# A change to a kernel

A Trainium2 kernel in raw Bass. Each change is traced through the code before it is run; then its result is given, and at the end why.

## The inputs

From the reference program:

~~~python
kernel_name = 'mk_adj_preln_d4_adj_r2_cc9ec0'
~~~

The reference program's inputs, by name, type and shape:

~~~text
x: float32 [16, 512, 128]
adj: float32 [16, 512, 512]
nodemask: float32 [16, 512]
L0_gnn_fc_w: float32 [128, 1024]
L0_gnn_fc_b: float32 [1024]
L0_gnn_q_w: float32 [128, 1]
L0_gnn_q_b: float32 [1]
L0_gnn_k_w: float32 [128, 1]
L0_gnn_k_b: float32 [1]
L0_gnn_fp_w: float32 [1024, 128]
L0_gnn_fp_b: float32 [128]
L1_gnn_W_w: float32 [128, 128]
L1_gnn_W_b: float32 [128]
L1_gnn_A: float32 [128, 128]
L1_gnn_gate_w: float32 [1, 256]
L1_gnn_gate_b: float32 [1]
L2_gnn_weight: float32 [5, 128, 128]
L2_gnn_w_ih: float32 [384, 128]
L2_gnn_w_hh: float32 [384, 128]
L2_gnn_b_ih: float32 [384]
L2_gnn_b_hh: float32 [384]
L3_gnn_w_se: float32 [3, 128]
L3_gnn_b_se: float32 [3]
L3_gnn_conv1_w: float32 [128, 128, 1]
L3_gnn_bn1_g: float32 [128]
L3_gnn_bn1_b: float32 [128]
L3_gnn_bn1_m: float32 [128]
L3_gnn_bn1_v: float32 [128]
L3_gnn_conv2_w: float32 [128, 128, 17]
L3_gnn_bn2_g: float32 [128]
L3_gnn_bn2_b: float32 [128]
L3_gnn_bn2_m: float32 [128]
L3_gnn_bn2_v: float32 [128]
L3_gnn_w_msg: float32 [128, 128]
L3_gnn_b_msg: float32 [128]
L3_gnn_w_ih: float32 [384, 256]
L3_gnn_b_ih: float32 [384]
L3_gnn_w_hh: float32 [384, 128]
L3_gnn_b_hh: float32 [384]
~~~

## The kernel

This version passes the check below. Parts that the changes do not touch are left out, as marked.

~~~python
import numpy as np
import concourse.bass as bass
from concourse import mybir
from contextlib import ExitStack
F32 = mybir.dt.float32
F32R = mybir.dt.float32r
ALU = mybir.AluOpType
ACT = mybir.ActivationFunctionType
GRAPHS, NODES, DIM = 16, 512, 128
P = 128
TILES = NODES // P
SLOTS = 2
ROUNDS = GRAPHS // SLOTS
HEADS = 8
LAYERS2 = 5
TAPS = 17
PAD = TAPS // 2
EPS = 1e-5
# ... lines 19 to 29 left out
COLS = (["fcb%d" % h for h in range(HEADS)] + ["qw", "kw", "fpb", "Wb", "gateb", "qb", "kb",
        "bih2r", "bih2z", "bih2n", "bhh2r", "bhh2z", "bhh2n", "v1", "v2", "g1", "g2", "b1", "b2", "m1", "m2",
        "bih3r", "bih3z", "bih3n", "bhh3r", "bhh3z", "bhh3n", "gw1", "gw2",
        "se0", "se1", "se2", "se3", "se4", "bse", "e3", "e4"])
CI = {n: i for i, n in enumerate(COLS)}
DCOLS = ["rz2r", "rz2z", "hn2", "rz3r", "rz3z", "hn3", "s1", "s2", "sh1", "sh2", "gb", "bias2", "bias1", "qkw",
# ... lines 36 to 49 stand in the diff
    "hn_rows": 1, "rows_high": 1, "rows_low": 1, "agg_banked": 1, "agg_high": 1, "agg_low": 1,
    "hn_banked": 1, "r_banked": 1, "z_banked": 1, "in_banked": 1, "hn": 1, "r": 1, "z": 1, "cand_a": 1, "cand_b": 1,
    "cand": 1, "zh": 1, "z_rest": 1, "z_cand": 1, "h_new": 1, "h_new_high": 1, "h_new_low": 1,
# ... lines 53 to 57 left out
def build(nc, x, adj, adjt, nmask, c2w, wraw, prew, fcw, fpw, cols_d, rows_d, out):
    with ExitStack() as ctx:
# ... lines 60 to 63 left out
        SL = range(SLOTS)
# ... lines 65 to 70 left out
        ident = sb("ident", [P, P])
        cols = sb("cols", [P, len(COLS)])
# ... lines 73 to 75 left out
        ob = sb("ob", [P, DIM])
        rows = sb("rows", [1, 2, P])
        mhalf = sb("mhalf", [P, TILES])
# ... lines 79 to 87 left out
        F = [sb(f"F{s}", [P, 8, NODES]) for s in SL]
        G = [F[s][:, :, :].rearrange("p (t a) n -> p t (a n)", a=2) for s in SL]
        HS = [sb(f"HS{s}", [P, 2, NODES], F32R) for s in SL]
        R, tiles = [], []
# ... lines 92 to 97 left out
        C1, acc, Y = [], [], []
# ... lines 99 to 103 left out
        HT = [sb(f"HT{s}", [P, NODES]) for s in SL]
        hN = [sb(f"hN{s}", [P, NODES]) for s in SL]
        X = [sb(f"X{s}", [P, TILES, DIM]) for s in SL]
        xin = [sb(f"xin{s}", [P, TILES, DIM]) for s in SL]
# ... lines 108 to 110 left out
        bst = [sb(f"bst{s}", [P, TILES, 6]) for s in SL]
        mv = [sb(f"mv{s}", [P, TILES, 2]) for s in SL]
        var = [sb(f"var{s}", [P, TILES]) for s in SL]
        rstd = [sb(f"rstd{s}", [P, TILES]) for s in SL]
# ... lines 115 to 119 left out
        B = [ctx.enter_context(nc.psum_tensor(f"banks{s}", [P, 4, 512], F32)) for s in SL]
        S = {name: sem(name) for name in PER}
        loaded = {n: [sem(f"{n}_loaded{s}") for s in SL] for n in ("xin", "adjN", "adjT", "nmask")}
        x_free = [sem(f"x_free{s}") for s in SL]
# ... lines 124 to 131 left out
        def after(name, turn, s, k=None):
            n = PER[name]
            k = n if k is None else k
            return S[name], turn * (SLOTS * n) + (SLOTS * (k - 1) + s + 1 if name in ALTERNATING else s * n + k)
        def tile_out(turn, s, j):
            return after("pt_act", turn, s) if j == TILES - 1 else after("pt_dve", turn, s, j + 1)
        def col(name):
            return cols[:, CI[name]:CI[name] + 1]
        def dcol(name):
            return dcols[:, DI[name]:DI[name] + 1]
        def part(t):
            return slice(t * P, (t + 1) * P)
        stage = [F[s][:, :, :].rearrange("p t n -> p (t n)") for s in SL]
        HH = [HS[s][:, 0, :] for s in SL]
        HL = [HS[s][:, 1, :] for s in SL]
        tick_dve = sb("tick_dve", [P, 2 + TILES, SLOTS])
# ... lines 148 to 151 left out
        def _(sp):
            def load(dst, src, signal):
                sp.dma_start(dst, src).then_inc(signal, 16)
            def nodes(t, g):
                return t[bass.ds(g, 1), :, :].rearrange("g (t p) n -> p (g t) n", p=P)
# ... lines 157 to 164 left out
            sp.wait_ge(setup_dve, 2)
            for s in SL:
                load(xin[s][:, :, :], nodes(x, s), loaded["xin"][s])
                load(adjN[s][:, :, :], nodes(adj, s), loaded["adjN"][s])
                load(adjT[s][:, :, :], nodes(adjt, s), loaded["adjT"][s])
                load(nm[s][:, :], nmask[s, :, :], loaded["nmask"][s])
            def round_of(it, more):
# ... lines 172 to 181 stand in the diff
                    for s in SL:
                        sp.wait_ge(*after("residual", it * 4 + 2, s))
                        load(nm[s][:, :], nmask[bass.ds(it * SLOTS + (SLOTS + s), 1), :, :].rearrange("g p t -> p (g t)"),
                             loaded["nmask"][s])
                    for s in SL:
                        sp.wait_ge(*after("weights3", it, s))
                        load(adjT[s][:, :, :], nodes(adjt, it * SLOTS + (SLOTS + s)), loaded["adjT"][s])
                for s in SL:
                    sp.wait_ge(*after("residual", it * 4 + 3, s))
                    sp.dma_start(nodes(out, it * SLOTS + s), X[s][:, :, :]).then_inc(x_free[s], 16)
# ... lines 192 to 194 left out
            for s in SL:
                sp.wait_ge(x_free[s], 16 * (ROUNDS + 1))
        @block.gpsimd
        def _(pool):
            pool.memset(ident[:, :], 0.0).then_inc(ident_ready, 1)
# ... lines 200 to 206 left out
            pool.memset(neg5[:, 1, 4:5], -1.0).then_inc(setup_pool, 1)
            pool.wait_ge(setup_dve, 1)
# ... lines 209 to 226 stand in the diff
                    pool.tensor_tensor(SC[u % 3][:, t, :], SC[u % 3][:, t, :], RELU[:, t, :], ALU.add)\
                        .then_inc(S["lifted"], 1)
                for u in range(UNITS):
# ... lines 230 to 255 stand in the diff
                pe.matmul(dst, w[0], xs[0], start=start, stop=False)
                pe.matmul(dst, w[0], xs[1], start=False, stop=False)
                return pe.matmul(dst, w[1], xs[0], start=False, stop=stop)
            def W(name, j=0, n=DIM):
                a = WCOL[name] + j * DIM
                return WH[:, a:a + n], WLO[:, a:a + n]
# ... lines 262 to 273 left out
            pe.matmul(B[1][:, 0, 0:DIM], col("fpb").broadcast_to([P, P]), ident[:, :], start=False, stop=True)
            pre = U[0][:, 2:4, :].rearrange("p t n -> p (t n)")
            for layer, (b, bank) in enumerate(WI2_BANKS):
# ... lines 277 to 306 stand in the diff
                    return last
                def key_rows(u):
                    h, s = u // SLOTS, u % SLOTS
                    if h == 0:
                        pe.wait_ge(*after("qk", it, s))
                    else:
# ... lines 313 to 320 stand in the diff
                    for j in range(TILES):
                        if u < UNITS:
# ... lines 323 to 333 left out
                        if 1 <= u <= UNITS:
                            h, s = (u - 1) // SLOTS, (u - 1) % SLOTS
                            turn = it * HEADS + h
                            if j == 0:
                                if h < 2:
                                    pe.wait_ge(*after("g_act", it, s))
                                    pe.wait_ge(*after("g_dve", it, s))
# ... lines 341 to 344 left out
                            for k in range(TILES):
                                last = pe.matmul(B[s][:, 2 + h % 2, part(j)], PT[s][:, k, part(j)],
                                                 G[s][:, k, h * DIM:(h + 1) * DIM], start=(k == 0), stop=(k == TILES - 1))
# ... lines 348 to 354 stand in the diff
                    mm3(B[s][:, 1, :], W("Ww"), (HH[s], HL[s])).then_inc(S["h1_banked"], 1)
# ... lines 356 to 361 stand in the diff
                for t in range(TILES):
                    for s in SL:
                        if t == 0:
                            pe.wait_ge(*after("t1_low", it, s))
                        if t >= 2:
                            pe.wait_ge(*after("s_masked", it, s, t - 1))
                        mm3(B[s][:, t % 2, :], (R[s][:, 2, part(t)], R[s][:, 3, part(t)]),
                            (R[s][:, 0, :], R[s][:, 1, :])).then_inc(S["s_banked"], 1)
                for s in SL:
                    pe.wait_ge(*after("h1_scaled", it, s))
                    for t in range(TILES):
                        pe.wait_ge(*after("att", it, s, t + 1))
                        last = pe.matmul(B[s][:, 2, :], F[s][:, 1, part(t)], PT[s][:, t, :], start=(t == 0),
# ... lines 375 to 380 stand in the diff
                        .then_inc(S["gate_banked"], 1)
                for s in SL:
# ... lines 383 to 389 stand in the diff
                    turn = it * LAYERS2 + layer
# ... lines 391 to 397 stand in the diff
                            last = pe.transpose(B[s][:, 0, part(t)], HT[s][:, part(t)], ident[:, :])
                        last.then_inc(S["hn_rows"], 1)
                    if n >= 1:
                        mm3(B[o][:, 0, :], W("WI2", 3 * before + 1), agg_o, start=False).then_inc(S["z_banked"], 1)
                    if n < LAYERS2 * SLOTS:
                        if layer == 0:
                            pe.wait_ge(*after("h_low", it * 4 + 2, s))
                        else:
                            pe.wait_ge(*after("h_new_low", it * (LAYERS2 - 1) + layer - 1, s))
# ... lines 407 to 414 left out
                        mm3(B[s][:, 3, :], W("hh2", 2), h).then_inc(S["hn_banked"], 1)
                        mm3(B[s][:, 0, :], W("hh2", 1), h, stop=False)
                        pe.wait_ge(*after("agg_low", turn, s))
                        mm3(B[s][:, 2, :], W("WI2", 3 * layer), agg, start=False).then_inc(S["r_banked"], 1)
                        mm3(B[s][:, 1, :], W("WI2", 3 * layer + 2), agg).then_inc(S["in_banked"], 1)
                for s in SL:
# ... lines 421 to 437 stand in the diff
                    pe.matmul(B[s][0:5, 2, :], neg5[:, 1, :], F[s][0:5, 2, :], start=False, stop=True,
                              skip_group_check=True).then_inc(S["aug_banked"], 1)
                    pe.matmul(B[s][0:5, 0, :], neg5[:, 0, :], F[s][0:5, 2, :], start=False, stop=True)\
# ... lines 441 to 450 left out
                for s in SL:
# ... lines 452 to 455 left out
                    pe.wait_ge(*after("msg", it, s))
                    for t in range(TILES):
                        pe.wait_ge(*after("weights3", it, s, t + 1))
                        last = pe.matmul(B[s][:, 3, :], F[s][:, 7, part(t)], PT[s][:, t, :], start=(t == 0),
# ... lines 460 to 465 stand in the diff
                    mm3(B[s][:, 1, :], W("hh3", 1), h, stop=False)
                    pe.wait_ge(*after("xc_low", it, s))
                    mm3(B[s][:, 2, :], W("hh3", 2), h).then_inc(S["hn_banked"], 1)
                    mm3(B[s][:, 0, :], W("ih3c", 0), c, start=False, stop=False)
                    mm3(B[s][:, 1, :], W("ih3c", 1), c, start=False, stop=False)
                    pe.wait_ge(*after("nmp_low", it, s))
                    mm3(B[s][:, 0, :], W("ih3n", 0), n, start=False).then_inc(S["r_banked"], 1)
# ... lines 473 to 481 stand in the diff
            act.wait_ge(setup_dve, 3)
            act.activation(WH[:, 0:WFIRST], stage[0], ACT.Copy).then_inc(w_split, 1)
# ... lines 484 to 500 stand in the diff
                    if u >= 1:
# ... lines 502 to 512 left out
                def tile_copy(u, j):
# ... lines 514 to 518 left out
                    act.activation(PT[s][:, j, :], B[j % 2][:, 1, :], ACT.Copy).then_inc(S["pt_act"], 1)
                UNITS = HEADS * SLOTS
                for u in range(-1, UNITS + 1):
                    for t in range(TILES):
                        if u + 1 < UNITS:
                            relu(u + 1, t)
                        if 0 <= u < UNITS:
# ... lines 526 to 539 stand in the diff
                    act.activation(R[s][:, 2, :], B[s][:, 2, :], ACT.Copy).then_inc(S["t1_high"], 1)
# ... lines 541 to 545 left out
                for s in SL:
                    act.wait_ge(*after("hp_banked", it, s))
                    act.activation(F[s][:, 2, :], B[s][:, 2, :], ACT.Relu).then_inc(S["hp"], 1)
# ... lines 549 to 552 left out
                def gate_act(s, cell, signal, bank, tile, bias, func):
                    act.wait_ge(*after(signal + "_banked", cell, s))
                    act.activation(F[s][:, tile, :], B[s][:, bank, :], func, bias=dcol(bias), scale=0.5)\
                        .then_inc(S[signal], 1)
                def cand_act(s, cell, bias):
# ... lines 558 to 564 stand in the diff
                    turn, cell = it * LAYERS2 + layer, it * (LAYERS2 + 1) + layer
                    cell_o = it * (LAYERS2 + 1) + before
                    start, end = n < LAYERS2 * SLOTS, n >= 1
                    if start:
                        act.wait_ge(*after("hn_rows", turn, s))
                        act.activation(R[s][:, 0, :], B[s][:, 0, :], ACT.Copy).then_inc(S["rows_high"], 1)
# ... lines 571 to 573 left out
                    if start:
                        act.wait_ge(*after("agg_banked", turn, s))
                        act.activation(R[s][:, 2, :], B[s][:, 1, :], ACT.Copy).then_inc(S["agg_high"], 1)
                        gate_act(s, cell, "hn", 3, 2, "hn2", ACT.Identity)
                    if end and before < LAYERS2 - 1:
                        act.wait_ge(*after("h_new", cell_o, o))
                        act.activation(HH[o], HT[o][:, :], ACT.Copy).then_inc(S["h_new_high"], 1)
# ... lines 581 to 598 stand in the diff
                                   bias=dcols[0:5, DI["bias2"]:DI["bias2"] + 1]).then_inc(S["aug"], 1)
                    act.wait_ge(*after("aug_banked", it, s, 2))
                    act.activation(F[s][0:5, 1, :], B[s][0:5, 0, :], ACT.Identity,
                                   bias=dcols[0:5, DI["bias1"]:DI["bias1"] + 1]).then_inc(S["aug"], 1)
# ... lines 603 to 606 left out
                for s in SL:
                    act.wait_ge(*after("c2_scaled", it, s))
                    act.activation(F[s][:, 4, :], F[s][:, 3, :], ACT.Relu, bias=dcol("sh2")).then_inc(S["xc_high"], 1)
# ... lines 610 to 621 stand in the diff
                dve.memset(X[s][:, :, :], 0.0).then_inc(x_free[s], 16)
# ... lines 623 to 627 left out
            dve.tensor_scalar(d2("t1", 2), c2("v1", 2), EPS, None, ALU.add).then_inc(setup_dve, 1)
# ... lines 629 to 634 left out
            dve.tensor_scalar(se2[:, :], c2("se0", 5), 2.0, None, ALU.mult)
# ... lines 636 to 652 left out
            dve.tensor_tensor(d2("s1", 2), c2("g1", 2), d2("r1", 2), ALU.mult).then_inc(setup_dve, 1)
            dve.wait_ge(setup_dve, 5)
            dve.tensor_tensor(d2("t1", 2), c2("m1", 2), d2("s1", 2), ALU.mult).then_inc(setup_dve, 1)
            dve.wait_ge(w_split, 1)
            dve.tensor_tensor(WLO[:, 0:WFIRST], stage[0], WH[:, 0:WFIRST].bitcast(F32),
                              ALU.subtract).then_inc(w_split, 1)
# ... lines 659 to 661 left out
            dve.tensor_tensor(VQL[:, :], VQ[:, :], VQH[:, :].bitcast(F32), ALU.subtract).then_inc(setup_dve, 1)
# ... lines 663 to 706 stand in the diff
                        dve.wait_ge(*after("tanh0", it, s))
                        dve.wait_ge(*after("x_half", it, s))
# ... lines 709 to 713 left out
                    if layer == 2:
                        dve.wait_ge(loaded["nmask"][s], it * 16 + 16)
                        for t in range(TILES):
                            last = dve.scalar_tensor_tensor(X[s][:, t, :], y[:, t, :], nm[s][:, t:t + 1], X[s][:, t, :],
                                                            ALU.mult, ALU.add)
# ... lines 719 to 742 stand in the diff
                    if t == 0:
# ... lines 744 to 777 left out
                def add_head(u):
                    h, s = u // SLOTS, u % SLOTS
                    turn = it * HEADS + h
                    if h == 0:
                        dve.wait_ge(*after("acc_start", it, s))
# ... lines 783 to 786 left out
                    for t in range(TILES):
                        last = dve.scalar_tensor_tensor(acc[s][:, part(t)], B[s][:, 2 + h % 2, part(t)], rden[s][:, t:t + 1],
                                                        acc[s][:, part(t)], ALU.mult, ALU.add)
                    last.then_inc(S["o_added"], 1)
# ... lines 791 to 798 stand in the diff
                        denominators(u - 1)
                    if u + 1 < UNITS:
# ... lines 801 to 806 stand in the diff
                for s in SL:
                    dve.wait_ge(loaded["adjT"][s], it * 16 + 16)
                    dve.tensor_scalar(U[s][:, :, :], adjT[s][:, :, :], 0.0, NEG1, ALU.is_le, ALU.mult)\
# ... lines 810 to 816 stand in the diff
                    dve.tensor_tensor(R[s][:, 3, :], B[s][:, 2, :], R[s][:, 2, :].bitcast(F32), ALU.subtract)\
                        .then_inc(S["t1_low"], 1)
                for t in range(TILES):
                    for s in SL:
                        if t == 0:
                            dve.wait_ge(*after("mask1", it, s))
# ... lines 823 to 831 left out
                for s in SL:
# ... lines 833 to 835 left out
                    dve.wait_ge(*after("h1n_banked", it, s))
                    for t in range(TILES):
# ... lines 838 to 843 stand in the diff
                    dve.wait_ge(*after("gate", it, s))
# ... lines 845 to 853 left out
                def cand_a(s, cell):
                    dve.wait_ge(*after("hn", cell, s))
                    dve.wait_ge(*after("r", cell, s))
                    dve.scalar_tensor_tensor(F[s][:, 3, :], F[s][:, 0, :], 1.0, F[s][:, 2, :], ALU.add, ALU.mult)\
                        .then_inc(S["cand_a"], 1)
                def cand_b(s, cell, in_bank):
                    dve.wait_ge(*after("cand_a", cell, s))
# ... lines 861 to 880 left out
                for n in range(LAYERS2 * SLOTS + 1):
                    s, layer = n % SLOTS, n // SLOTS
                    o, before = (n - 1) % SLOTS, (n - 1) // SLOTS
                    turn, cell = it * LAYERS2 + layer, it * (LAYERS2 + 1) + layer
# ... lines 885 to 906 left out
                for s in SL:
                    dve.wait_ge(*after("c1_high", it, s))
# ... lines 909 to 915 stand in the diff
                    dve.tensor_tensor(R[s][:, 1, :], F[s][:, 4, :], R[s][:, 0, :].bitcast(F32), ALU.subtract)\
                        .then_inc(S["xc_low"], 1)
# ... lines 918 to 931 stand in the diff
    from concourse import mybir as _mybir
# ... lines 933 to 975 left out
~~~

## The check

Each version is built for the chip and then run in the instruction-level simulator with its race detector on. The run must end, and the outputs must be finite and agree with the reference within bounds. A version can fail by a data race, a semaphore race, a deadlock, NaN or inf, wrong values, a read of memory that it has not written, or a refusal by the build. The simulator fills memory that was never written with NaN and refuses most reads of bytes that still belong to an earlier tile.

## Change 1, to the kernel above

~~~diff
--- before.py
+++ after.py
@@ -36,14 +36,15 @@
          "t1", "t2", "r1", "r2", "tq"]
 DI = {n: i for i, n in enumerate(DCOLS)}
 PER = {
-    "stats": 1, "aggregated": 1, "variance": 1, "rstd": 1, "normed": 1, "h_banked": 1, "h_high": 2, "h_low": 1,
+    "stats": 1, "aggregated": 1, "variance": 1, "rstd": 1, "normed": 1, "h_banked": 1, "h_high": 1, "h_low": 1,
+    "h": 1,
     "y_banked": 1, "residual": 1,
     "mask0": 1, "qk_banked": 1, "qk": 1, "q99": 1, "g_banked": 8, "g_act": 4, "g_dve": 4,
     "kb_banked": 1, "masked": 4, "relu": 4, "lifted": 4, "kmax_q": 1, "neg_max": 1, "exp_bias": 1, "exped": 4,
     "pt_banked": 4, "pt_dve": 3, "pt_act": 1,
     "rden": 1, "o_banked": 1, "o_added": 1,
     "acc_start": 1, "x_half": 1, "tanh0": 1,
-    "mask1": 1, "h1_banked": 1, "h1_high": 2, "h1_low": 1, "t1_banked": 1, "t1_high": 1, "t1_low": 1, "h1n_banked": 1,
+    "mask1": 1, "h1_banked": 1, "h1_high": 1, "h1": 1, "h1_low": 1, "t1_banked": 1, "t1_high": 1, "t1_low": 1, "h1n_banked": 1,
     "s_banked": 4, "s_masked": 4, "s_negmax": 4, "s_exped": 4, "att": 4, "rden1": 1, "h1_scaled": 1, "hp_banked": 1,
     "hp": 1, "gate_banked": 1, "gate": 1, "h_less_hp": 1, "gate_e": 1, "y1": 1,
     "adjacency": 1,
@@ -172,10 +173,10 @@
                 for s in SL:
                     sp.wait_ge(*after("masked", it * HEADS + HEADS - 1, s))
                     load(adjN[s][:, :, :], nodes(adj, it * SLOTS + s), loaded["adjN"][s])
+                for s in SL:
+                    sp.wait_ge(*after("x_half", it, s))
+                    load(xin[s][:, :, :], nodes(x, it * SLOTS + ((SLOTS if more else 0) + s)), loaded["xin"][s])
                 if more:
-                    for s in SL:
-                        sp.wait_ge(*after("x_half", it, s))
-                        load(xin[s][:, :, :], nodes(x, it * SLOTS + (SLOTS + s)), loaded["xin"][s])
                     for s in SL:
                         sp.wait_ge(*after("adjacency", it, s))
                         load(adjN[s][:, :, :], nodes(adj, it * SLOTS + (SLOTS + s)), loaded["adjN"][s])
@@ -209,18 +210,20 @@
             pool.tensor_tensor(dcols[:, DI["r1"]:DI["r1"] + 2], dcols[:, DI["t1"]:DI["t1"] + 2], mhalf[:, 0:2],
                                ALU.pow).then_inc(setup_pool, 1)
             UNITS = HEADS * SLOTS
+            def rstd_of(s, turn):
+                pool.wait_ge(*after("variance", turn, s))
+                pool.tensor_tensor(rstd[s][:, :], var[s][:, :], mhalf[:, :], ALU.pow).then_inc(S["rstd"], 1)
+            for s in SL:
+                rstd_of(s, 0)
             with pool.Fori(0, ROUNDS) as it:
-                def rstd_of(s, layer):
-                    turn = it * 4 + layer
-                    pool.wait_ge(*after("variance", turn, s))
-                    pool.tensor_tensor(rstd[s][:, :], var[s][:, :], mhalf[:, :], ALU.pow).then_inc(S["rstd"], 1)
-                for s in SL:
-                    rstd_of(s, 0)
                 for s in SL:
                     pool.wait_ge(loaded["adjN"][s], it * 32 + 16)
                     pool.tensor_tensor(tick_pool[:, s:s + 1], mhalf[:, 0:1], mhalf[:, 0:1], ALU.add)
                     pool.tensor_scalar(adjN[s][:, :, :], adjN[s][:, :, :], -1.0, -NEG0, ALU.add, ALU.mult)\
                         .then_inc(S["mask0"], 1)
+                def whole(s, turn):
+                    pool.wait_ge(*after("h_low", it * 4 + turn + 1, s))
+                    pool.tensor_tensor(HT[s][:, :], HH[s].bitcast(F32), HL[s].bitcast(F32), ALU.add).then_inc(S["h"], 1)
                 def lift(u, t):
                     turn = it * HEADS + u // SLOTS
                     pool.wait_ge(*after("relu", turn, u % SLOTS, t + 1))
@@ -230,26 +233,36 @@
                     for t in range(TILES):
                         lift(u, t)
                 for s in SL:
-                    rstd_of(s, 1)
+                    rstd_of(s, it * 4 + 1)
+                for s in SL:
+                    whole(s, 0)
+                for s in SL:
+                    pool.wait_ge(*after("h1_low", it, s))
+                    pool.tensor_tensor(F[s][:, 0, :], R[s][:, 0, :].bitcast(F32), R[s][:, 1, :].bitcast(F32), ALU.add)\
+                        .then_inc(S["h1"], 1)
                 for t in range(TILES):
                     for s in SL:
                         pool.wait_ge(*after("s_exped", it, s, t + 1))
                         pool.tensor_tensor(PT[s][:, t, :], U[s][:, t, :], adjT[s][:, t, :], ALU.mult)\
                             .then_inc(S["att"], 1)
                 for s in SL:
-                    rstd_of(s, 2)
+                    rstd_of(s, it * 4 + 2)
                 for layer in range(LAYERS2 - 1):
                     for s in SL:
                         pool.wait_ge(*after("h_new_high", it * (LAYERS2 - 1) + layer, s))
                         pool.tensor_tensor(HL[s], HT[s][:, :], HH[s].bitcast(F32), ALU.subtract)\
                             .then_inc(S["h_new_low"], 1)
                 for s in SL:
-                    rstd_of(s, 3)
+                    rstd_of(s, it * 4 + 3)
+                for s in SL:
+                    whole(s, 2)
                 for t in range(TILES):
                     for s in SL:
                         pool.wait_ge(*after("dist_exped", it, s, t + 1))
                         pool.tensor_tensor(PT[s][:, t, :], U[s][:, t, :], adjT[s][:, t, :], ALU.mult)\
                             .then_inc(S["weights3"], 1)
+                for s in SL:
+                    rstd_of(s, it * 4 + 4)
         @block.tensor
         def _(pe):
             def mm3(dst, w, xs, start=True, stop=True):
@@ -277,30 +290,30 @@
                 last = pe.matmul(B[b][:, bank, P:4 * P], pre[:, part(layer)], pre[:, LAYERS2 * DIM:(LAYERS2 + 3) * DIM])
             last.then_inc(setup_pe, 1)
             pe.wait_ge(w_split, 4)
+            def transpose_in(s, turn):
+                pe.wait_ge(*after("normed", turn, s))
+                for t in range(TILES):
+                    last = pe.transpose(B[s][:, 0, part(t)], hN[s][:, part(t)], ident[:, :])
+                last.then_inc(S["h_banked"], 1)
+            for s in SL:
+                transpose_in(s, 0)
             with pe.Fori(0, ROUNDS) as it:
-                def transpose_in(s, layer):
-                    pe.wait_ge(*after("normed", it * 4 + layer, s))
-                    for t in range(TILES):
-                        last = pe.transpose(B[s][:, 0, part(t)], hN[s][:, part(t)], ident[:, :])
-                    last.then_inc(S["h_banked"], 1)
                 def transpose_out(s, layer, y):
                     for t in range(TILES):
                         last = pe.transpose(B[s][:, 1, part(t)], y[:, part(t)], ident[:, :])
                     last.then_inc(S["y_banked"], 1)
-                for s in SL:
-                    transpose_in(s, 0)
-                for s in SL:
+                def query_keys(s):
                     pe.wait_ge(*after("h_low", it * 4, s))
                     for t in range(TILES):
                         last = mm3(B[s][:, 1, 16 * t:16 * t + 16], (HH[s][:, part(t)], HL[s][:, part(t)]),
                                    (VQH[:, :], VQL[:, :]))
                     last.then_inc(S["qk_banked"], 1)
-                    for t in range(TILES):
-                        for half in range(2):
-                            if t >= 1:
-                                pe.wait_ge(*after("g_dve" if half else "g_act", it, s, t))
-                            mm3(B[s][:, 2 + half, :], (HH[s][:, part(t)], HL[s][:, part(t)]),
-                                W("M", 4 * half, 4 * DIM)).then_inc(S["g_banked"], 1)
+                def values(s, t):
+                    for half in range(2):
+                        if t >= 1:
+                            pe.wait_ge(*after("g_dve" if half else "g_act", it, s, t))
+                        mm3(B[s][:, 2 + half, :], (HH[s][:, part(t)], HL[s][:, part(t)]),
+                            W("M", 4 * half, 4 * DIM)).then_inc(S["g_banked"], 1)
                 def rows_of(s, bank, column):
                     for t in range(TILES):
                         last = pe.transpose(B[s][:, bank, part(t)], column(t).broadcast_to([P, P]), ident[:, :])
@@ -313,8 +326,15 @@
                         pe.wait_ge(*after("masked", it * HEADS + h - 1, s))
                     rows_of(s, 0, lambda t: QK[s][:, t, HEADS + h:HEADS + h + 1]).then_inc(S["kb_banked"], 1)
                 UNITS = HEADS * SLOTS
+                query_keys(0)
+                values(0, 0)
                 key_rows(0)
+                query_keys(1)
+                for t in range(1, TILES):
+                    values(0, t)
                 key_rows(1)
+                for t in range(TILES):
+                    values(1, t)
                 for u in range(UNITS + 1):
                     if u + 2 < UNITS:
                         key_rows(u + 2)
@@ -348,7 +368,7 @@
                             if j == TILES - 1:
                                 last.then_inc(S["o_banked"], 1)
                 for s in SL:
-                    transpose_in(s, 1)
+                    transpose_in(s, it * 4 + 1)
                 for s in SL:
                     pe.wait_ge(*after("h_low", it * 4 + 1, s))
                     pe.wait_ge(*after("residual", it * 4, s))
@@ -356,6 +376,8 @@
                 for s in SL:
                     pe.wait_ge(*after("h1_low", it, s))
                     mm3(B[s][:, 2, :], W("As"), (R[s][:, 0, :], R[s][:, 1, :])).then_inc(S["t1_banked"], 1)
+                for s in SL:
+                    pe.wait_ge(*after("h1", it, s))
                     for t in range(TILES):
                         last = pe.transpose(B[s][:, 3, part(t)], F[s][:, 0, part(t)], ident[:, :])
                     last.then_inc(S["h1n_banked"], 1)
@@ -375,6 +397,7 @@
                                          stop=(t == TILES - 1))
                     last.then_inc(S["hp_banked"], 1)
                 for s in SL:
+                    pe.wait_ge(*after("h", it * 3, s))
                     pe.matmul(B[s][:, 3, :], col("gw1").broadcast_to([P, P]), HT[s][:, :], start=True, stop=False)
                     pe.wait_ge(*after("hp", it, s))
                     pe.matmul(B[s][:, 3, :], col("gw2").broadcast_to([P, P]), F[s][:, 2, :], start=False, stop=True)\
@@ -383,7 +406,7 @@
                     pe.wait_ge(*after("y1", it, s))
                     transpose_out(s, 1, Y[s])
                 for s in SL:
-                    transpose_in(s, 2)
+                    transpose_in(s, it * 4 + 2)
                 for n in range(LAYERS2 * SLOTS + 1):
                     s, layer = n % SLOTS, n // SLOTS
                     o, before = (n - 1) % SLOTS, (n - 1) // SLOTS
@@ -391,7 +414,7 @@
                     h, agg, agg_o = (HH[s], HL[s]), (R[s][:, 2, :], R[s][:, 3, :]), (R[o][:, 2, :], R[o][:, 3, :])
                     if n < LAYERS2 * SLOTS:
                         if layer == 0:
-                            pe.wait_ge(*after("h_high", it * 4 + 2, s))
+                            pe.wait_ge(*after("h", it * 3 + 1, s))
                         else:
                             pe.wait_ge(*after("h_new", it * (LAYERS2 + 1) + layer - 1, s))
                         for t in range(TILES):
@@ -421,17 +444,18 @@
                     pe.wait_ge(*after("h_new", it * (LAYERS2 + 1) + LAYERS2 - 1, s))
                     transpose_out(s, 2, HT[s])
                 for s in SL:
-                    transpose_in(s, 3)
+                    transpose_in(s, it * 4 + 3)
                 for s in SL:
                     pe.wait_ge(*after("h_low", it * 4 + 3, s))
                     pe.wait_ge(*after("residual", it * 4 + 2, s))
                     mm3(B[s][:, 1, :], W("c1"), (HH[s], HL[s])).then_inc(S["c1_banked"], 1)
-                    pe.matmul(B[s][0:5, 2, :], cols[:, CI["se0"]:CI["se0"] + 5], HT[s][:, :])\
-                        .then_inc(S["s3_banked"], 1)
                     for t in range(TILES):
                         mm3(B[s][:, 3, part(t)], (HH[s][:, part(t)], HL[s][:, part(t)]), W("msg"), stop=False)
                         last = pe.matmul(B[s][:, 3, part(t)], rows[0:1, 1, :], rows[0:1, 0, :], start=False, stop=True)
                     last.then_inc(S["msg_banked"], 1)
+                    pe.wait_ge(*after("h", it * 3 + 2, s))
+                    pe.matmul(B[s][0:5, 2, :], cols[:, CI["se0"]:CI["se0"] + 5], HT[s][:, :])\
+                        .then_inc(S["s3_banked"], 1)
                 for s in SL:
                     pe.wait_ge(*after("sq3", it, s))
                     pe.matmul(B[s][0:5, 0, :], se2[:, :], HT[s][:, :], start=True, stop=False)
@@ -460,6 +484,9 @@
                                          stop=(t == TILES - 1))
                     last.then_inc(S["nmp_banked"], 1)
                 for s in SL:
+                    if s == 1:
+                        pe.wait_ge(*after("r", it * (LAYERS2 + 1) + LAYERS2, 0))
+                        transpose_in(0, it * 4 + 4)
                     h, c, n = (HH[s], HL[s]), (R[s][:, 0, :], R[s][:, 1, :]), (R[s][:, 2, :], R[s][:, 3, :])
                     pe.wait_ge(*after("dist_exped", it, s))
                     mm3(B[s][:, 0, :], W("hh3", 0), h, stop=False)
@@ -473,9 +500,12 @@
                     mm3(B[s][:, 3, :], W("ih3c", 2), c, stop=False)
                     mm3(B[s][:, 3, :], W("ih3n", 2), n, start=False).then_inc(S["in_banked"], 1)
                     mm3(B[s][:, 1, :], W("ih3n", 1), n, start=False).then_inc(S["z_banked"], 1)
-                for s in SL:
-                    pe.wait_ge(*after("h_new", it * (LAYERS2 + 1) + LAYERS2, s))
-                    transpose_out(s, 3, Y[s])
+                pe.wait_ge(*after("h_new", it * (LAYERS2 + 1) + LAYERS2, 0))
+                transpose_out(0, 3, Y[0])
+                pe.wait_ge(*after("r", it * (LAYERS2 + 1) + LAYERS2, 1))
+                transpose_in(1, it * 4 + 4)
+                pe.wait_ge(*after("h_new", it * (LAYERS2 + 1) + LAYERS2, 1))
+                transpose_out(1, 3, Y[1])
         @block.scalar
         def _(act):
             act.wait_ge(w_loaded, 8 * 16)
@@ -484,17 +514,15 @@
             act.activation(WH[:, WFIRST:WALL], stage[1][:, 0:WALL - WFIRST], ACT.Copy).then_inc(w_split, 1)
             act.activation(VQH[:, :], VQ[:, :], ACT.Copy).then_inc(setup_act, 1)
             act.wait_ge(setup_dve, 7)
+            def h_high(s, turn):
+                act.wait_ge(*after("h_banked", turn, s))
+                act.activation(HH[s], B[s][:, 0, :], ACT.Relu).then_inc(S["h_high"], 1)
+            for s in SL:
+                h_high(s, 0)
             with act.Fori(0, ROUNDS) as it:
-                def h_high(s, layer):
-                    act.wait_ge(*after("h_banked", it * 4 + layer, s))
-                    act.activation(HT[s][:, :], B[s][:, 0, :], ACT.Relu).then_inc(S["h_high"], 1)
-                    act.activation(HH[s], B[s][:, 0, :], ACT.Relu).then_inc(S["h_high"], 1)
-                for s in SL:
-                    h_high(s, 0)
-                for s in SL:
-                    for t in range(TILES):
-                        act.wait_ge(*after("g_banked", it, s, 2 * t + 1))
-                        act.activation(G[s][:, t, 0:4 * DIM], B[s][:, 2, :], ACT.Copy).then_inc(S["g_act"], 1)
+                def g_copy(s, t):
+                    act.wait_ge(*after("g_banked", it, s, 2 * t + 1))
+                    act.activation(G[s][:, t, 0:4 * DIM], B[s][:, 2, :], ACT.Copy).then_inc(S["g_act"], 1)
                 def relu(u, t):
                     h, s = u // SLOTS, u % SLOTS
                     act.wait_ge(*after("masked", it * HEADS + h, s, t + 1))
@@ -526,14 +554,15 @@
                             softmax_exp(u, t)
                         if t == TILES - 1 and 0 <= u - 1 < UNITS:
                             tile_copy(u - 1, t)
+                        if u + 1 < SLOTS:
+                            g_copy(u + 1, t)
                 for s in SL:
                     act.wait_ge(*after("o_added", it * HEADS + HEADS - 1, s))
                     act.activation(Y[s], acc[s], ACT.Tanh, scale=0.5).then_inc(S["tanh0"], 1)
                 for s in SL:
-                    h_high(s, 1)
+                    h_high(s, it * 4 + 1)
                 for s in SL:
                     act.wait_ge(*after("h1_banked", it, s))
-                    act.activation(F[s][:, 0, :], B[s][:, 1, :], ACT.Identity, bias=col("Wb")).then_inc(S["h1_high"], 1)
                     act.activation(R[s][:, 0, :], B[s][:, 1, :], ACT.Identity, bias=col("Wb")).then_inc(S["h1_high"], 1)
                 for s in SL:
                     act.wait_ge(*after("t1_banked", it, s))
@@ -558,7 +587,9 @@
                     act.wait_ge(*after("cand_b", cell, s))
                     act.activation(F[s][:, 4, :], F[s][:, 3, :], ACT.Tanh, bias=col(bias)).then_inc(S["cand"], 1)
                 for s in SL:
-                    h_high(s, 2)
+                    act.wait_ge(*after("h_banked", it * 4 + 2, s))
+                    act.activation(HT[s][:, :], B[s][:, 0, :], ACT.Relu).then_inc(S["h"], 1)
+                    act.activation(HH[s], B[s][:, 0, :], ACT.Relu).then_inc(S["h_high"], 1)
                 for n in range(LAYERS2 * SLOTS + 1):
                     s, layer = n % SLOTS, n // SLOTS
                     o, before = (n - 1) % SLOTS, (n - 1) // SLOTS
@@ -581,18 +612,18 @@
                     if start:
                         gate_act(s, cell, "r", 2, 0, "rz2r", ACT.Tanh)
                 for s in SL:
-                    h_high(s, 3)
+                    h_high(s, it * 4 + 3)
                 for s in SL:
                     act.wait_ge(*after("c1_banked", it, s))
                     act.activation(F[s][:, 6, :], B[s][:, 1, :], ACT.Relu, bias=dcol("sh1"), scale=dcol("s1"))\
                         .then_inc(S["c1_high"], 1)
                     act.activation(C1[s][:, 0, PAD:PAD + NODES], B[s][:, 1, :], ACT.Relu, bias=dcol("sh1"),
                                    scale=dcol("s1")).then_inc(S["c1_high"], 1)
+                    act.wait_ge(*after("msg_banked", it, s))
+                    act.activation(F[s][:, 7, :], B[s][:, 3, :], ACT.Relu).then_inc(S["msg"], 1)
                     act.wait_ge(*after("s3_banked", it, s))
                     act.activation(F[s][0:5, 2, :], B[s][0:5, 2, :], ACT.Square, bias=cols[0:5, CI["bse"]:CI["bse"] + 1])\
                         .then_inc(S["sq3"], 1)
-                    act.wait_ge(*after("msg_banked", it, s))
-                    act.activation(F[s][:, 7, :], B[s][:, 3, :], ACT.Relu).then_inc(S["msg"], 1)
                 for s in SL:
                     act.wait_ge(*after("aug_banked", it, s, 1))
                     act.activation(F[s][0:5, 0, :], B[s][0:5, 2, :], ACT.Identity,
@@ -610,12 +641,15 @@
                     act.activation(R[s][:, 0, :], F[s][:, 3, :], ACT.Relu, bias=dcol("sh2")).then_inc(S["xc_high"], 1)
                     act.wait_ge(*after("nmp_banked", it, s))
                     act.activation(R[s][:, 2, :], B[s][:, 3, :], ACT.Copy).then_inc(S["nmp_high"], 1)
-                for s in SL:
-                    cell = it * (LAYERS2 + 1) + LAYERS2
+                cell = it * (LAYERS2 + 1) + LAYERS2
+                for s in SL:
                     gate_act(s, cell, "hn", 2, 2, "hn3", ACT.Identity)
                     gate_act(s, cell, "r", 0, 0, "rz3r", ACT.Tanh)
+                    if s == 1:
+                        h_high(0, it * 4 + 4)
                     gate_act(s, cell, "z", 1, 1, "rz3z", ACT.Tanh)
                     cand_act(s, cell, "bih3n")
+                h_high(1, it * 4 + 4)
         @block.vector
         def _(dve):
             for s in SL:
@@ -663,44 +697,48 @@
             dve.wait_ge(w_split, 3)
             dve.tensor_tensor(WLO[:, WFIRST:WALL], stage[1][:, 0:WALL - WFIRST],
                               WH[:, WFIRST:WALL].bitcast(F32), ALU.subtract).then_inc(w_split, 1)
+            def norm_stats(s, turn, src):
+                for t in range(TILES):
+                    last = dve.bn_stats(bst[s][:, t, :], src[s][:, t, :])
+                last.then_inc(S["stats"], 1)
+                dve.wait_ge(*after("stats", turn, s))
+                dve.memset(tick_dve[:, 0, s:s + 1], 0.0)
+                for t in range(TILES):
+                    last = dve.bn_aggr(mv[s][:, t, :], bst[s][:, t, :])
+                last.then_inc(S["aggregated"], 1)
+                dve.wait_ge(*after("aggregated", turn, s))
+                dve.tensor_scalar(var[s][:, :], mv[s][:, :, 1], EPS, None, ALU.add).then_inc(S["variance"], 1)
+            def norm_scale(s, turn, src):
+                dve.wait_ge(*after("rstd", turn, s))
+                for t in range(TILES):
+                    last = dve.tensor_scalar(hN[s][:, part(t)], src[s][:, t, :], mv[s][:, t, 0:1], rstd[s][:, t:t + 1],
+                                             ALU.subtract, ALU.mult)
+                last.then_inc(S["normed"], 1)
+            def h_low(s, turn):
+                dve.wait_ge(*after("h_high", turn, s))
+                dve.scalar_tensor_tensor(HL[s], B[s][:, 0, :], 0.0, HH[s].bitcast(F32), ALU.max, ALU.subtract)\
+                    .then_inc(S["h_low"], 1)
+            for s in SL:
+                dve.wait_ge(loaded["xin"][s], 16)
+                norm_stats(s, 0, xin)
+            for s in SL:
+                norm_scale(s, 0, xin)
+            for s in SL:
+                h_low(s, 0)
             with dve.Fori(0, ROUNDS) as it:
-                def norm_stats(s, layer):
+                def norm(layer):
                     turn = it * 4 + layer
-                    if layer == 0:
-                        src = xin[s]
-                        dve.wait_ge(loaded["xin"][s], it * 16 + 16)
-                    else:
-                        src = X[s]
+                    for s in SL:
                         dve.wait_ge(*after("residual", turn - 1, s))
-                    for t in range(TILES):
-                        last = dve.bn_stats(bst[s][:, t, :], src[:, t, :])
-                    last.then_inc(S["stats"], 1)
-                def norm_var(s, layer):
-                    turn = it * 4 + layer
-                    dve.wait_ge(*after("stats", turn, s))
-                    dve.memset(tick_dve[:, 0, s:s + 1], 0.0)
-                    for t in range(TILES):
-                        last = dve.bn_aggr(mv[s][:, t, :], bst[s][:, t, :])
-                    last.then_inc(S["aggregated"], 1)
-                    dve.wait_ge(*after("aggregated", turn, s))
-                    dve.tensor_scalar(var[s][:, :], mv[s][:, :, 1], EPS, None, ALU.add).then_inc(S["variance"], 1)
-                def norm_scale(s, layer):
-                    turn = it * 4 + layer
-                    src = xin[s] if layer == 0 else X[s]
-                    dve.wait_ge(*after("rstd", turn, s))
-                    for t in range(TILES):
-                        last = dve.tensor_scalar(hN[s][:, part(t)], src[:, t, :], mv[s][:, t, 0:1], rstd[s][:, t:t + 1],
-                                                 ALU.subtract, ALU.mult)
-                    last.then_inc(S["normed"], 1)
-                def norm(layer):
-                    for s in SL:
-                        norm_stats(s, layer)
-                        norm_var(s, layer)
-                    for s in SL:
-                        norm_scale(s, layer)
-                    for s in SL:
-                        dve.wait_ge(*after("h_high", it * 4 + layer, s))
-                        dve.tensor_tensor(HL[s], HT[s][:, :], HH[s].bitcast(F32), ALU.subtract).then_inc(S["h_low"], 1)
+                        norm_stats(s, turn, X)
+                    for s in SL:
+                        norm_scale(s, turn, X)
+                    for s in SL:
+                        if layer == 2:
+                            dve.wait_ge(*after("h_high", turn, s))
+                            dve.tensor_tensor(HL[s], HT[s][:, :], HH[s].bitcast(F32), ALU.subtract).then_inc(S["h_low"], 1)
+                        else:
+                            h_low(s, turn)
                 def add_residual(s, layer):
                     turn = it * 4 + layer
                     if layer == 0:
@@ -719,24 +757,15 @@
                     elif layer > 0:
                         last = dve.tensor_tensor(X[s][:, :, :], y, X[s][:, :, :], ALU.add)
                     last.then_inc(S["residual"], 1)
-                norm(0)
-                for s in SL:
-                    dve.scalar_tensor_tensor(acc[s].rearrange("p (t n) -> p t n", t=TILES),
-                                             hN[s][:, :].rearrange("p (t n) -> p t n", t=TILES), 0.0,
-                                             ob[:, :].unsqueeze(1).broadcast_to([P, TILES, DIM]), ALU.max, ALU.add)\
-                        .then_inc(S["acc_start"], 1)
-                for s in SL:
+                def query_keys(s):
                     dve.wait_ge(*after("qk_banked", it, s))
                     dve.tensor_tensor(QK[s][:, :, :], B[s][:, 1, 0:64].rearrange("p (t c) -> p t c", t=TILES),
                                       CQ[:, :].unsqueeze(1).broadcast_to([P, TILES, 2 * HEADS]), ALU.add).then_inc(S["qk"], 1)
                     dve.wait_ge(*after("qk", it, s))
                     dve.tensor_scalar(Q99[s][:, :, :], QK[s][:, :, 0:HEADS], 99.0, None, ALU.mult).then_inc(S["q99"], 1)
-                    for t in range(TILES):
-                        dve.wait_ge(*after("g_banked", it, s, 2 * t + 2))
-                        dve.tensor_copy(G[s][:, t, 4 * DIM:8 * DIM], B[s][:, 3, :]).then_inc(S["g_dve"], 1)
-                for s in SL:
-                    dve.wait_ge(x_free[s], it * 16 + 16)
-                    dve.tensor_scalar(X[s][:, :, :], xin[s][:, :, :], 0.5, None, ALU.add).then_inc(S["x_half"], 1)
+                def g_copy(s, t):
+                    dve.wait_ge(*after("g_banked", it, s, 2 * t + 2))
+                    dve.tensor_copy(G[s][:, t, 4 * DIM:8 * DIM], B[s][:, 3, :]).then_inc(S["g_dve"], 1)
                 def masked_keys(u, t):
                     h, s = u // SLOTS, u % SLOTS
                     turn = it * HEADS + h
@@ -791,8 +820,12 @@
                 UNITS = HEADS * SLOTS
                 for u in range(-1, UNITS + 2):
                     for t in range(TILES):
+                        if t == 0 and u + 1 < SLOTS:
+                            query_keys(u + 1)
                         if u + 1 < UNITS:
                             masked_keys(u + 1, t)
+                        if u + 1 < SLOTS:
+                            g_copy(u + 1, t)
                         if t < TILES - 1 and 0 <= u - 1 < UNITS:
                             tile_copy(u - 1, t)
                     if 0 <= u - 1 < UNITS:
@@ -801,6 +834,16 @@
                         exp_bias(u + 1)
                     if 0 <= u - 2 < UNITS:
                         add_head(u - 2)
+                    if u == 0:
+                        for s in SL:
+                            dve.scalar_tensor_tensor(acc[s].rearrange("p (t n) -> p t n", t=TILES),
+                                                     hN[s][:, :].rearrange("p (t n) -> p t n", t=TILES), 0.0,
+                                                     ob[:, :].unsqueeze(1).broadcast_to([P, TILES, DIM]), ALU.max, ALU.add)\
+                                .then_inc(S["acc_start"], 1)
+                    if u == 1:
+                        for s in SL:
+                            dve.wait_ge(x_free[s], it * 16 + 16)
+                            dve.tensor_scalar(X[s][:, :, :], xin[s][:, :, :], 0.5, None, ALU.add).then_inc(S["x_half"], 1)
                 for s in SL:
                     add_residual(s, 0)
                 norm(1)
@@ -810,7 +853,8 @@
                         .then_inc(S["mask1"], 1)
                 for s in SL:
                     dve.wait_ge(*after("h1_high", it, s))
-                    dve.tensor_tensor(R[s][:, 1, :], F[s][:, 0, :], R[s][:, 0, :].bitcast(F32), ALU.subtract)\
+                    dve.scalar_tensor_tensor(R[s][:, 1, :], B[s][:, 1, :], col("Wb"), R[s][:, 0, :].bitcast(F32), ALU.add,
+                                             ALU.subtract)\
                         .then_inc(S["h1_low"], 1)
                 for s in SL:
                     dve.wait_ge(*after("t1_high", it, s))
@@ -838,6 +882,7 @@
                         last = dve.tensor_scalar(F[s][:, 1, part(t)], B[s][:, 3, part(t)], rden[s][:, t:t + 1], None, ALU.mult)
                     last.then_inc(S["h1_scaled"], 1)
                 for s in SL:
+                    dve.wait_ge(*after("h", it * 3, s))
                     dve.wait_ge(*after("hp", it, s))
                     dve.tensor_tensor(F[s][:, 4, :], HT[s][:, :], F[s][:, 2, :], ALU.subtract).then_inc(S["h_less_hp"], 1)
                 for s in SL:
@@ -909,7 +954,13 @@
                     dve.tensor_tensor(C1[s][:, 1, PAD:PAD + NODES], F[s][:, 6, :],
                                       C1[s][:, 0, PAD:PAD + NODES].bitcast(F32), ALU.subtract).then_inc(S["c1_low"], 1)
                 for s in SL:
+                    dve.wait_ge(loaded["xin"][s], it * 16 + 32)
+                    norm_stats(s, it * 4 + 4, xin)
+                for s in SL:
+                    norm_scale(s, it * 4 + 4, xin)
+                for s in SL:
                     dve.wait_ge(*after("c2_banked", it, s))
+                    dve.wait_ge(*after("h", it * 3 + 2, s))
                     dve.scalar_tensor_tensor(F[s][:, 3, :], B[s][:, 2, :], dcol("s2"), HT[s][:, :], ALU.mult, ALU.add)\
                         .then_inc(S["c2_scaled"], 1)
                     dve.wait_ge(*after("xc_high", it, s))
@@ -918,14 +969,15 @@
                     dve.wait_ge(*after("nmp_high", it, s))
                     dve.tensor_tensor(R[s][:, 3, :], B[s][:, 3, :], R[s][:, 2, :].bitcast(F32), ALU.subtract)\
                         .then_inc(S["nmp_low"], 1)
-                for s in SL:
-                    cell = it * (LAYERS2 + 1) + LAYERS2
+                cell = it * (LAYERS2 + 1) + LAYERS2
+                for s in SL:
                     cand_a(s, cell)
                     cell_zh(s, cell)
                     cand_b(s, cell, 3)
                     cell_end(s, cell, Y[s])
                 for s in SL:
                     add_residual(s, 3)
+                    h_low(s, it * 4 + 4)
 def kernel(**inputs):
     import numpy as _np
     import concourse.bacc as _bacc
~~~

### Trace

1. Hunks in order.
 - PER: `h_high` and `h1_high` go from 2 to 1; `h` and `h1` are new.
 - SP: the `xin` load leaves `if more`.
 - Pool: `rstd_of` takes a turn and gains a prologue and a turn `it*4+4`. `whole` writes HT, and another add writes `F[s][:,0,:]`.
 - PE: turn 0 of `transpose_in` moves to a prologue plus the round's tail (bank 0). `query_keys`/`values` interleave with `key_rows`. Waits on `h` and `h1` appear, and s3 follows msg.
 - ACT: `h_high` writes HH only, `g_copy` joins the u loop, msg precedes sq3, and the tail gains `h_high`.
 - DVE: `h_low` and `h1_low` read PSUM. Next-round norm stands before c2; `acc_start` and `x_half` go to u=0 and u=1.

2. Counts of the input semaphore. The prologue waits `loaded["xin"]` at 16. Round `it` waits `it * 16 + 32`; SP now adds 16 every round. Round 0 needs 32, round 3 needs 80 and round 7 needs 144. The loads give 16+16·8=144. In the last round index `it*SLOTS+s` stays in bounds, at most 15. Does the load overwrite xin early? SP waits `x_half(it)`, an increment on the last DVE read of that data; the `norm_scale` read precedes it on DVE, whose queue the Trainium skill's PSUM page gives as strict FIFO. Closed.

3. Turns. Norm turn 0 is the prologue; round `it` does turns 4it+1 to 4it+4 on DVE, Pool, PE and ACT. The last is 32, and each signal rises by 2 per turn. `residual` stays at turns 4it to 4it+3, and `norm(1)` waits `turn - 1`. These agree.

4. Two engines increment `h`. Round 0: Pool `whole(s,0)` gives 1, 2; ACT layer 2 gives 3, 4; Pool `whole(s,2)` gives 5, 6. Round 1 begins at 7, which is `after("h", 3, 0)`. Can ACT's increment come before Pool's second? ACT waits `h_banked` of turn 2. PE issues that only after its gate loop waited `h` at 1 and 2. Can Pool's 5 precede ACT's 4? Pool waits `h_low(it*4+3)`, reached through PE, which waited 3 and 4 at layer 0. Both handovers are ordered.

5. HT contents. `whole(s,0)` overwrites the last round's HT; its wait lies a whole attention phase past the final cell. `whole(s,2)` overwrites the GRU's state: `transpose_out(s, 2, HT[s])` precedes `transpose_in` turn 3 on PE, and the latter feeds `h_low` turn 3. Moved readers: the gate matmul, `h_less_hp`, s3 and `c2_scaled` each wait `h`. The se2 matmul follows s3 on PE. In layer 2, DVE reads HT but waits `h_high`, one ACT instruction later; ACT is strict FIFO, so HT is written by then. PE's layer 0 wait is on `h` for it*3+1, the HT write itself.

6. HH and HL. Could turn 4it+4 destroy operands of `hh3` or of `whole`? For s=0, `transpose_in(0)` stands after all s=0 matmuls, and matmuls complete in order. PE had also waited `h(it*3+2)`, so Pool's read is over. For s=1 the same holds. ACT writes HH after `h_banked`; DVE writes HL after `h_high`.

7. PSUM bank 0 in the tail. It holds r until ACT reads it; PE waits `r` of that slot before transposing in. ACT then reads bank 0, then DVE by the `h_high` wait. PE's next write there is `key_rows`, behind `qk`, whose DVE instruction follows `h_low`. Bank 1 takes the y transposes after `h_new`; next round's `query_keys` waits `h_low`, which on DVE follows both residual adds. Banks 2 and 3 were consumed before that too. No two engines meet in a bank.

8. Tail cycle test. DVE blocks in `norm_scale(it*4+4)` on Pool's `rstd`, which follows weights3. Does weights3 need a DVE result from after that point? It needs `dist_exped`, issued by ACT before `c2_scaled` is awaited. The PE lines before it need h, sq3 and aug; `c1_low` is issued earlier on DVE. Lines 441 to 450 and 603 to 606 are left out; the printed order shows no cycle. Then PE waits `r(0)`, which ACT gives after `hn(0)`, both from s=0 banks. ACT's `h_high(0)` after `r(1)` needs transposes PE already issued. PE's `h_new(0)` needs ACT's z(0), cand(0), which precede s=1. `r(1)` and `h_new(1)` follow likewise. No cycle.

9. Attention start. PE issues qk(0), values(0,0), keys(0), qk(1), values(0,1). DVE at u=-1 does `query_keys(0)`, masked(0,0), `g_copy(0,0)`; ACT does relu(0,0), g_copy(0,0). So values(0,1) gets both signals at 1, and values(0,3) gets 3. keys(1) waits DVE's `query_keys(1)` at u=0, t=0, which follows `exp_bias(0)`. That depends on unit 0, whose keys are out. ACT at u=0 does relu(1,0), exp(0,0), g_copy(1,0), feeding values(1,1). Increment order remains slot 0's four, then slot 1's. PT transposes write bank 1 only after both `qk` reads, because both `key_rows` waited.

10. h1. R[0] comes from bank 1 plus Wb, and R[1] is `B + Wb - R[0]`, with one PSUM input. PE's next write to bank 1 is at t=1 of s_banked, after `t1_low`, later on DVE. Pool rebuilds F[0] from R, touching no PSUM; G's last PE read precedes `h1_banked`. PE waits `h1` before transposing, which also protects R[0] from layer 2's rows. The fp32r pair sum differs from the direct value only by the low part's rounding.

11. `acc_start` at u=0 precedes `add_head(0)` at u=2; hN keeps turn 4it until `norm(1)`. hN's tail rewrite follows turn 3's `h_banked` through `h_high`. `x_half` still waits `x_free`. Aliases of acc and Y are left out, but the acc write only moves later and still precedes its first reader.

12. Prologue bank 0 held setup products. The transposes wait `normed`, which on DVE follows the printed setup work; ACT waits `setup_dve` at 7. No use before writing appears.

13. No fault stands. The riskiest access is the tail transpose into bank 0 while the round still runs, closed by the wait on `r` and by PE's order after the slot's HH reads. Residual doubt lies in the unprinted lines. The forecast is a pass.

Verdict before the run: it passes the check (chance of passing: 83 in 100).

### Result

The version failed with a data race.

~~~text
PsumBankConflict: PSUM bank conflict (core 0): PE WRITE(banks0) and the earlier Activation READ(banks0) both use PSUM bank 0, partitions 0-31, and nothing orders them: the earlier instruction is Activation instruction #179 and engine PE is only synchronized with Activation instructions through #178.
Prior Instruction I-3344 : ACT Activation out=[dt.float32r@HS0_set:[[1024, 128], [1, 512]]] in=[dt.float32@banks0_set:[[2048, 128], [1, 512]], 0, 1, 0] func=ActivationFunctionType.Relu  update:S[h_high]++1
Current Instruction I-1884 :  PE Matmult wait:S[h]>=R[PE_tmp_1881] out=[dt.float32@banks0_set:[[2048, 128], [1, 128]]] in=[dt.float32@ident_set:[[128, 128], [1, 128]], dt.float32@HT0_set:[[512, 128], [1, 128]]] start_tensor_calc=True stop_tensor_calc=True is_transpose=True tile_size=(128, 128) tile_position=(0, 0) 
~~~

## Trying a fix

The message names PE's transpose of `HT0` into bank 0 of `banks0` as the current write, and the ACT `Relu` into `HS0`, instruction #179, as the earlier read. In layer 2, ACT reads `B[s][:, 0, :]` twice: first into `HT[s]`, raising `h`, then into `HH[s]`, raising `h_high`. Change 1 made PE's layer 0 wait `after("h", it * 3 + 1, s)`, which is 3 for slot 0 in round 0 and covers ACT only through #178. The wait protects the `HT` operand and leaves the second bank read open. The repair tried here orders PE after the second read. `h_high` now rises once per turn and slot, so `after("h_high", it * 4 + 2, s)` does that and, ACT being in order, covers `HT` too. Swapping the ACT lines would need other waits reconsidered. At the other printed turns, bank 0's next PE write follows `h_low`.

~~~diff
--- before.py
+++ after.py
@@ -415,5 +415,5 @@
                     if n < LAYERS2 * SLOTS:
                         if layer == 0:
-                            pe.wait_ge(*after("h", it * 3 + 1, s))
+                            pe.wait_ge(*after("h_high", it * 4 + 2, s))
                         else:
                             pe.wait_ge(*after("h_new", it * (LAYERS2 + 1) + layer - 1, s))
~~~

In round 0 PE waits for `h_high` 5 and 6, each raised by the ACT instruction that last reads that slot's bank 0. The `h` increments 3 and 4 come earlier on ACT, so Pool's 5 and 6, reached through PE and `h_low`, still follow them. DVE's low part in this turn reads `HT` and no bank. No count or space changes. A second fault in the tail or in the unprinted aliases may have been hidden, which is the main risk. Chance of passing: 80 in 100.

The patched version passed the check.

The pass confirms that waiting on `h_high` orders PE's layer 0 transposes behind both bank 0 reads; the patched version was not run on a chip. It cures the fault and adds no order beyond that. It gives up the overlap of those transposes with ACT's HH activation, and takes back this one wait of the change. Keeping the `h` wait beside it would order nothing more. The other hunks passed together, none tested alone.

## Why change 1 failed

The deciding rule comes from the message and from the Trainium skill's PSUM page: a TensorE write and a ScalarE read in one bank and quadrant must be ordered. Before the change, PE waited `after("h_high", it * 4 + 2, s)` with `h_high` at 2 per turn, so both reads were finished. That page says the overlap raises `PSUM_COLLISION` and mostly gives the reader wrong data, so a run on a chip would go wrong when the two overlap (not run).

The trace in hindsight. Step 5 reached the exact line and stopped short: "PE's layer 0 wait is on `h` for it*3+1, the HT write itself." It tested only whether the transpose's source was written, not whether its destination bank was free.

Step 7 traced bank 0 only in the tail and the start of the next round, so its "No two engines meet in a bank" was never tested for turn 2. Its claim that the awaited `h_low` "on DVE follows both residual adds" is also false for slot 0: the last DVE loop runs `add_residual(s, 3)` and `h_low(s, it * 4 + 4)` slot by slot, so slot 0's `h_low` precedes slot 1's add. This is harmless, since each slot's bank 1 needs only its own add. Step 1 listed "Waits on `h` and `h1` appear" without naming the `h_high` wait they displaced, and left ACT's separate turn-2 block out of the list. Comparing the removed wait, at a count of 2 per turn, with the new one shows that one of ACT's two bank reads lost its cover; the patched version restores that wait at the new count of 1. Step 13's "No fault stands" and its choice of riskiest access fail with it.

To carry over. When a wait is moved to an earlier signal of the same producer, check the destination of the waiting instruction as well as its source: every earlier read or write by another engine of the bytes it writes, and in PSUM of the same bank and quadrant, must be covered by the new signal or by another wait.
